# A change to a kernel

A Trainium2 kernel in raw Bass. Each change is traced through the code before it is run; then its result is given, and at the end why.

## The inputs

The reference program's inputs, by name, type and shape:

~~~text
L0_attn_x: float32 [8, 512, 256]
L0_attn_Wq: float32 [256, 1024]
L0_attn_Wk: float32 [256, 1024]
L0_attn_Wv: float32 [256, 1024]
L0_attn_W_pre_th: float32 [16, 16]
L0_attn_W_post_th: float32 [16, 16]
L0_attn_mem_k: float32 [16, 4, 64]
L0_attn_mem_v: float32 [16, 4, 64]
L0_attn_head_scale_params: float32 [1, 16, 1, 1]
L0_attn_Wg: float32 [256, 1024]
L0_attn_bg: float32 [1024]
L0_attn_Wo: float32 [1024, 256]
L0_ffn_cn_w1: float32 [256, 256]
L0_ffn_cn_b1: float32 [256]
L0_ffn_cn_w2: float32 [256, 128]
L0_ffn_cn_b2: float32 [128]
L0_ffn_cn_w3: float32 [128, 64]
L0_ffn_cn_b3: float32 [64]
L0_ffn_cn_w4: float32 [64, 1]
L0_ffn_cn_b4: float32 [1]
L0_ffn_gc_w1: float32 [256, 128]
L0_ffn_gc_b1: float32 [128]
L0_ffn_gc_w2: float32 [128, 64]
L0_ffn_gc_b2: float32 [64]
L0_ffn_gc_w3: float32 [64, 1]
L0_ffn_gc_b3: float32 [1]
L0_ffn_adaptive_range: float32 [1]
~~~

## The kernel

This version passes the check below. Parts that the changes do not touch are left out, as marked.

~~~python
import concourse.bass as bass
from concourse import mybir
import math
from contextlib import ExitStack
F32 = mybir.dt.float32
ALU = mybir.AluOpType
ACT = mybir.ActivationFunctionType
AX = mybir.AxisListType
B, N, D = 8, 512, 256
H, DH, MEM, TOPK = 16, 64, 4, 64
CYCLES = 3
P = 128
TPB = N // P
TILES = B * TPB
IG = 8
GPT = P // IG
GPB = N // IG
PAIRS = H // 2
HD = H * DH
J = N + MEM
SBUFS = 5
LAG = 4
FMAX = float(3.4028234663852886e38)
LN_EPS = 1e-5
QK_SCALE = 10.0
DOWN = 2.0 ** -40
WINDOW = 32
TARGET = 47.5
ROUND = 1.5 * 2.0 ** 23
SUMSQ_LIMIT = 2.0 ** -24
FIRST_TOP = TOPK // IG - 1
def normal_quantile(p):
    lo, hi = -9.0, 9.0
    for _ in range(60):
        mid = (lo + hi) / 2
        lo, hi = (mid, hi) if 0.5 * (1 + math.erf(mid / math.sqrt(2))) < p else (lo, mid)
    return lo
def tiles_of(dram, b):
    return dram[b * N:(b + 1) * N, :].rearrange("(t p) d -> p t d", p=P)
def ffn_phase(nc, tag, X, W, x_dram, out_dram):
    with ExitStack() as c:
        def sb(name, shape):
            return c.enter_context(nc.sbuf_tensor(f"{tag}_{name}", shape, F32))
        def sem(name):
            return c.enter_context(nc.semaphore(f"{tag}_{name}"))
        xn = [sb(f"xn{i}", [P, TPB, D]) for i in range(2)]
        stats = sb("stats", [P, 2, TPB, 6])
        mv = sb("mv", [P, 2, TPB, 2])
        rstd = sb("rstd", [P, 2, TPB])
        ST = sb("state", [P, 2, B, N])
        xsum = sb("xsum", [P, 2, B])
        g1 = sb("g1", [P, B])
        g2 = sb("g2", [64, B])
        gth = sb("gth", [P, B])
        offs = sb("offs", [P, B])
        h1 = [sb(f"h1_{i}", [P, 2, N]) for i in range(2)]
        h2 = [sb(f"h2_{i}", [P, N]) for i in range(2)]
        h3 = [sb(f"h3_{i}", [64, N]) for i in range(2)]
        tf = [sb(f"tf{i}", [P, N]) for i in range(2)]
        cs = sb("cs", [P, N])
        mo = sb("mo", [P, N])
        mp = sb("mp", [P, N])
        bank = [c.enter_context(nc.psum_tensor(f"{tag}_bank{i}", [P, 512], F32)) for i in range(8)]
        x_loaded = sem("x_loaded")
        stats_ready = sem("stats_ready")
        rstd_ready = sem("rstd_ready")
        xn_ready = sem("xn_ready")
        xn_turned = sem("xn_turned")
        state_in = sem("state_in")
        g_mm = sem("g_mm")
        g_act = sem("g_act")
        offs_ready = sem("offs_ready")
        w1_done, w2_done, w3_done, w4_done = (sem(f"w{i}_done") for i in (1, 2, 3, 4))
        h1_ready, h2_ready, h3_ready, tf_ready = (sem(n) for n in ("h1_ready", "h2_ready", "h3_ready", "tf_ready"))
        waited = sem("waited")
        vec = sem("vec")
        upd_done = sem("upd_done")
        back_turned = sem("back_turned")
        x_added = sem("x_added")
        stored = sem("stored")
        block = c.enter_context(nc.Block())
        SKEW = 3
        @block.sync
        def _(sp):
            if x_dram is not None:
                for b in range(B):
                    sp.dma_start(X[:, b * TPB:(b + 1) * TPB, :], tiles_of(x_dram, b)).then_inc(x_loaded, 16)
            for b in range(B):
                sp.wait_ge(x_added, 2 * (b + 1))
                sp.dma_start(tiles_of(out_dram, b), X[:, b * TPB:(b + 1) * TPB, :]).then_inc(stored, 16)
            sp.wait_ge(stored, 16 * B)
        @block.vector
        def _(dve):
            dve.sem_inc(upd_done, B)
            if x_dram is not None:
                dve.wait_ge(x_loaded, 16 * B)
            with dve.Fori(0, B // 2) as r:
                for s in range(2):
                    for t in range(TPB):
                        nc.vector.bn_stats(out=stats[:, s, t, :],
                                           in_=X[:, bass.ds(r * (2 * TPB) + (s * TPB + t), 1), :]).then_inc(vec, 1)
                    dve.wait_ge(vec, r * 16 + 8 * s + 4)
                    dve.sem_inc(waited, 1)
                    for t in range(TPB):
                        last = nc.vector.bn_aggr(out=mv[:, s, t, :], in_=stats[:, s, t, :])
                        last.then_inc(vec, 1)
                    dve.wait_ge(vec, r * 16 + 8 * s + 8)
                    nc.vector.tensor_scalar(mv[:, s, :, 1], mv[:, s, :, 1], LN_EPS, None,
                                            ALU.add).then_inc(stats_ready, 1)
                    dve.wait_ge(rstd_ready, r * 2 + s + 1)
                    dve.wait_ge(xn_turned, r * 2 + s + 1)
                    for t in range(TPB):
                        last = nc.vector.tensor_scalar(
                            xn[s][:, t, :], X[:, bass.ds(r * (2 * TPB) + (s * TPB + t), 1), :],
                            mv[:, s, t, 0:1], rstd[:, s, t:t + 1], ALU.subtract, ALU.mult)
                    last.then_inc(xn_ready, 1)
                    dve.wait_ge(xn_ready, r * 2 + s + 1)
            dve.wait_ge(g_act, 3)
            nc.vector.tensor_scalar(offs[:, :], gth[:, :], W.sgn_ar07[:, 0:1], W.sgn01[:, 0:1], ALU.mult,
                                    ALU.add).then_inc(offs_ready, 1)
            dve.wait_ge(offs_ready, 1)
            with dve.Fori(0, CYCLES) as cyc:
                for b in range(B):
# ... lines 124 to 127 left out
                    dve.wait_ge(upd_done, cyc * B + (B + b))
                    nc.vector.tensor_scalar(cs[:, :], tf[b % 2][:, :], W.sgn_ar03[:, 0:1], offs[:, b:b + 1],
                                            ALU.mult, ALU.add).then_inc(vec, 1)
                    dve.wait_ge(vec, at + 1)
                    nc.vector.tensor_tensor(mo[:, :], cs[:, :], p, ALU.mult).then_inc(vec, 1)
                    nc.vector.tensor_tensor(mp[:, :], cs[:, :], o, ALU.mult).then_inc(vec, 1)
                    dve.wait_ge(vec, at + 3)
                    nc.vector.tensor_tensor(o, o, mo[:, :], ALU.add).then_inc(vec, 1)
# ... lines 136 to 145 left out
        def _(pool):
            with pool.Fori(0, B // 2) as r:
                for s in range(2):
                    pool.wait_ge(stats_ready, r * 2 + s + 1)
                    nc.gpsimd.tensor_tensor(rstd[:, s, :], mv[:, s, :, 1], W.neghalf[:, 0:TPB],
                                            ALU.pow).then_inc(rstd_ready, 1)
# ... lines 152 to 220 left out
        def _(act):
            act.sem_inc(state_in, 4)
            act.sem_inc(tf_ready, 1)
            with act.Fori(0, B // 2) as r:
                for s in range(2):
                    act.wait_ge(xn_turned, r * 2 + s + 3)
                    for half in range(2):
                        nc.scalar.activation(ST[:, half, bass.ds(r * 2 + s, 1), :], bank[2 * s + half][:, :],
                                             ACT.Identity,
                                             accum_out=xsum[:, half, bass.ds(r * 2 + s, 1)]).then_inc(state_in, 1)
            for i, (dst, rows, src, w_bias, scale, func) in enumerate((
                    (g1, P, bank[4], W.gc_b1, 1.0 / N, ACT.Gelu),
                    (g2, 64, bank[5], W.gc_b2, 1.0, ACT.Gelu),
                    (gth, P, bank[6], W.gc_b3h, 0.5, ACT.Tanh))):
                act.wait_ge(g_mm, i + 1)
                nc.scalar.activation(dst[0:rows, :], src[0:rows, 0:B], func, bias=w_bias[0:rows, 0:1],
                                     scale=scale).then_inc(g_act, 1)
            with act.Fori(0, CYCLES) as cyc:
                for k in range(B + SKEW):
                    if k < B:
                        b = k
                        if b >= 2:
                            act.wait_ge(w2_done, cyc * B + (b - 1))
                        for m in range(2):
                            act.wait_ge(w1_done, cyc * (2 * B) + (2 * b + m + 1))
                            nc.scalar.activation(h1[b % 2][:, m, :], bank[2 * (b % 2) + m][:, :], ACT.Gelu,
                                                 bias=W.cn_b1[:, m:m + 1]).then_inc(h1_ready, 1)
                    if 0 <= k - 1 < B:
                        b = k - 1
                        if b >= 2:
                            act.wait_ge(w3_done, cyc * B + (b - 1))
                        act.wait_ge(w2_done, cyc * B + (b + 1))
                        nc.scalar.activation(h2[b % 2][:, :], bank[4][:, :], ACT.Gelu,
                                             bias=W.cn_b2[:, 0:1]).then_inc(h2_ready, 1)
                    if 0 <= k - 2 < B:
                        b = k - 2
                        if b >= 2:
                            act.wait_ge(w4_done, cyc * B + (b - 1))
                        act.wait_ge(w3_done, cyc * B + (b + 1))
                        nc.scalar.activation(h3[b % 2][:, :], bank[5][0:64, :], ACT.Gelu,
                                             bias=W.cn_b3[0:64, 0:1]).then_inc(h3_ready, 1)
                    if 0 <= k - 3 < B:
                        b = k - 3
                        act.wait_ge(upd_done, cyc * B + (B + b - 1))
                        act.wait_ge(w4_done, cyc * B + (b + 1))
                        nc.scalar.activation(tf[b % 2][:, :], bank[6][:, :], ACT.Tanh, bias=W.cn_b4h[:, 0:1],
                                             scale=0.5).then_inc(tf_ready, 1)
class Weights:
    pass
def place_weights(nc, ctx, W):
    def sb(name, shape):
        return ctx.enter_context(nc.sbuf_tensor(name, shape, F32))
    W.cn_w1 = sb("cn_w1", [P, 2, 256])
    W.cn_w2 = sb("cn_w2", [P, 2, P])
    W.cn_w3 = sb("cn_w3", [P, 64])
    W.cn_w4r = sb("cn_w4r", [64, P])
    W.cn_b1 = sb("cn_b1", [P, 2])
    W.cn_b2 = sb("cn_b2", [P, 1])
    W.cn_b3 = sb("cn_b3", [64, 1])
    W.cn_b4h = sb("cn_b4h", [P, 1])
    W.gc_w1 = sb("gc_w1", [P, 2, P])
    W.gc_w2 = sb("gc_w2", [P, 64])
    W.gc_w3r = sb("gc_w3r", [64, P])
    W.gc_b1 = sb("gc_b1", [P, 1])
    W.gc_b2 = sb("gc_b2", [64, 1])
    W.gc_b3h = sb("gc_b3h", [P, 1])
    W.sgn_ar07 = sb("sgn_ar07", [P, 1])
    W.sgn_ar03 = sb("sgn_ar03", [P, 1])
    W.sgn01 = sb("sgn01", [P, 1])
    W.ident = sb("ident", [P, P])
    W.neghalf = sb("neghalf", [P, 32])
    W.Wo = sb("Wo", [P, PAIRS, D])
    W.bgh = sb("bgh", [P, PAIRS])
    W.mixpre = sb("mixpre", [P, P])
    W.mixpost = sb("mixpost", [P, P])
    W.diagmask = sb("diagmask", [P, IG])
    W.diagmask_all = sb("diagmask_all", [P, IG])
    W.half = sb("half", [P, 1])
    W.iotaM = sb("iotaM", [P, WINDOW])
    W.rankM = sb("rankM", [P, 1])
    W.ones = sb("ones", [P, P])
    W.memkT = sb("memkT", [P, H, MEM])
def setup_phase(nc, W, X, a, x1_dram):
    with ExitStack() as c:
        def tmp(name, shape):
            return c.enter_context(nc.sbuf_tensor(name, shape, F32))
        def sem(name):
            return c.enter_context(nc.semaphore(name))
# ... lines 309 to 317 left out
        own = tmp("own", [P, IG])
        iota = tmp("iota", [P, IG])
        row = tmp("row", [P, 1])
        rowi = tmp("rowi", [P, IG])
        mk = tmp("mk", [H * MEM, 2, DH])
# ... lines 323 to 325 left out
        turned = c.enter_context(nc.psum_tensor("turned", [P, H * MEM], F32))
# ... lines 327 to 329 left out
        made = sem("made")
        built = sem("built")
        mk_ss = sem("mk_ss")
        mk_rn = sem("mk_rn")
        mk_n = sem("mk_n")
        mk_t = sem("mk_t")
        block = c.enter_context(nc.Block())
        loads = [
            (W.cn_w1[:, :, :], a["cn_w1"].rearrange("(k p) n -> p k n", p=P)),
            (W.cn_w2[:, :, :], a["cn_w2"].rearrange("(k p) n -> p k n", p=P)),
            (W.cn_w3[:, :], a["cn_w3"]),
            (w4c[0:64, :], a["cn_w4"]),
            (W.cn_b1[:, :], a["cn_b1"].rearrange("(m p) -> p m", p=P)),
            (W.cn_b2[:, :], a["cn_b2"].rearrange("(p o) -> p o", o=1)),
            (W.cn_b3[:, :], a["cn_b3"].rearrange("(p o) -> p o", o=1)),
            (b4c[:, :], bcast(a["cn_b4"], [[0, P], [1, 1]])),
            (W.gc_w1[:, :, :], a["gc_w1"].rearrange("(k p) n -> p k n", p=P)),
            (W.gc_w2[:, :], a["gc_w2"]),
            (g3c[0:64, :], a["gc_w3"]),
            (W.gc_b1[:, :], a["gc_b1"].rearrange("(p o) -> p o", o=1)),
            (W.gc_b2[:, :], a["gc_b2"].rearrange("(p o) -> p o", o=1)),
            (g3b[:, :], bcast(a["gc_b3"], [[0, P], [1, 1]])),
            (arc[:, :], bcast(a["adaptive_range"], [[0, P], [1, 1]])),
            (W.Wo[:, :, :], a["Wo"].rearrange("(q p) n -> p q n", p=P)),
            (bgc[:, :], a["bg"].rearrange("(q p) -> p q", p=P)),
            (hsc[0:64, :], bcast(a["head_scale"], [[0, 64], [2, PAIRS]])),
            (hsc[64:128, :], bcast(a["head_scale"], [[0, 64], [2, PAIRS]], 1)),
            (mk[:, 0, :], a["mem_k"].rearrange("h m d -> (h m) d")),
            (mk[:, 1, :], a["mem_k"].rearrange("h m d -> (h m) d")),
        ]
        for g in range(H):
            loads.append((wpre[IG * g:IG * g + IG, :], bcast(a["W_pre_th"], [[0, IG], [H, H]], g)))
            loads.append((wpost[IG * g:IG * g + IG, :], bcast(a["W_post_th"], [[0, IG], [H, H]], g)))
        @block.sync
        def _(sp):
            with nc.allow_non_contiguous_dma("small constants, once"):
                for dst, src in loads:
                    sp.dma_start(dst, src).then_inc(loaded, 16)
        @block.scalar
        def _(act):
            for b in range(B):
                act.dma_start(X[:, b * TPB:(b + 1) * TPB, :], tiles_of(a["x"], b)).then_inc(x_loaded, 16)
            act.wait_ge(zeroed, 1)
            act.dma_start(x1_dram[TILES * P:(TILES + 1) * P, :], zero_tile[:, :]).then_inc(x_loaded, 16)
            act.wait_ge(x_loaded, 16 * (B + 1))
        @block.gpsimd
        def _(pool):
            made_n = 0
            def link(ins):
                ins.then_inc(made, 1)
                nonlocal made_n
                made_n += 1
                pool.wait_ge(made, made_n)
            link(nc.gpsimd.memset(ones[:, :], 1.0))
            link(nc.gpsimd.memset(W.neghalf[:, :], -0.5))
            link(nc.gpsimd.memset(sgn[0:64, :], 1.0))
            link(nc.gpsimd.memset(sgn[64:128, :], -1.0))
            nc.gpsimd.memset(zero_tile[:, :], 0.0).then_inc(zeroed, 1)
            pool.wait_ge(zeroed, 1)
            for i in range(IG):
                link(nc.gpsimd.memset(iota[:, i:i + 1], float(i)))
            for i in range(WINDOW):
                link(nc.gpsimd.memset(W.iotaM[:, i:i + 1], ROUND + i))
            link(nc.gpsimd.memset(W.half[:, :], 0.5))
            link(nc.gpsimd.memset(W.ident[:, :], 0.0))
            link(nc.gpsimd.affine_select(out=W.ident[:, :], in_=W.ident[:, :], compare_op=ALU.not_equal,
                                         fill=1.0, base=0, pattern=[[-1, P]], channel_multiplier=1))
            pool.wait_ge(mk_ss, 1)
            nc.gpsimd.tensor_tensor(mrn[:, :], mss[:, :], W.neghalf[0:H * MEM, 0:1], ALU.pow).then_inc(mk_rn, 1)
        @block.vector
        def _(dve):
            done = [0]
            def link(ins):
                ins.then_inc(built, 1)
                done[0] += 1
                dve.wait_ge(built, done[0])
            dve.wait_ge(loaded, 16 * len(loads))
            dve.wait_ge(made, IG + WINDOW + 7)
            tt, ts = nc.vector.tensor_tensor, nc.vector.tensor_scalar
            link(tt(mk2[:, :], mk[:, 0, :], mk[:, 0, :], ALU.mult))
            link(nc.vector.reduce_sum(mss[:, :], mk2[:, :], axis=AX.X))
            ts(mss[:, :], mss[:, :], 1e-24, None, ALU.max).then_inc(mk_ss, 1)
            link(ts(W.cn_w4r[:, :], ones[0:64, :], w4c[0:64, 0:1], None, ALU.mult))
            link(ts(W.gc_w3r[:, :], ones[0:64, :], g3c[0:64, 0:1], None, ALU.mult))
            link(ts(W.cn_b4h[:, :], b4c[:, :], 0.5, None, ALU.mult))
            link(ts(W.gc_b3h[:, :], g3b[:, :], 0.5, None, ALU.mult))
            link(ts(W.bgh[:, :], bgc[:, :], 0.5, None, ALU.mult))
            link(ts(W.sgn01[:, :], sgn[:, :], 0.1, None, ALU.mult))
            link(tt(arc[:, :], arc[:, :], sgn[:, :], ALU.mult))
            link(ts(W.sgn_ar07[:, :], arc[:, :], 0.7, None, ALU.mult))
            link(ts(W.sgn_ar03[:, :], arc[:, :], 0.3, None, ALU.mult))
            link(nc.vector.reduce_sum(own[:, :], W.ident[:, :].rearrange("p (k i) -> p i k", i=IG), axis=AX.X))
            link(tt(rowi[:, :], own[:, :], iota[:, :], ALU.mult))
            link(nc.vector.reduce_sum(row[:, :], rowi[:, :], axis=AX.X))
            link(ts(W.diagmask[:, :], iota[:, :], row[:, 0:1], -2.0, ALU.is_gt, ALU.mult))
            link(ts(W.diagmask_all[:, :], iota[:, :], row[:, 0:1], -FMAX, ALU.is_gt, ALU.mult))
            link(ts(future[:, :], row[:, :], -2.0, 63.0 + 2.0 * (IG - 1), ALU.mult, ALU.add))
            link(ts(W.rankM[:, :], future[:, :], ROUND, None, ALU.add))
            link(ts(wpre[:, :], wpre[:, :], QK_SCALE, DOWN, ALU.mult, ALU.mult))
            for w, m in ((wpre, W.mixpre), (wpost, W.mixpost)):
                for h in range(H):
                    last = ts(m[:, h * IG:(h + 1) * IG], own[:, :], w[:, h:h + 1], None, ALU.mult)
                link(last)
            link(ts(hsc[:, :], hsc[:, :], 0.5, None, ALU.mult))
            for q in range(PAIRS):
                last = ts(W.Wo[:, q, :], W.Wo[:, q, :], hsc[:, q:q + 1], None, ALU.mult)
            link(last)
            dve.wait_ge(mk_rn, 1)
            ts(mk[:, :, :], mk[:, :, :], mrn[:, 0:1], None, ALU.mult).then_inc(mk_n, 1)
            dve.wait_ge(mk_t, 1)
            link(nc.vector.tensor_copy(W.memkT[:, :, :], turned[:, :].rearrange("p (h m) -> p h m", m=MEM)))
        @block.tensor
        def _(pe):
            pe.wait_ge(mk_n, 1)
            nc.tensor.transpose(turned[:, :], mk[:, :, :].rearrange("p a d -> p (a d)"),
                                W.ident[0:H * MEM, 0:H * MEM]).then_inc(mk_t, 1)
def group_width(n):
    return n * IG + IG + MEM
def attention_phase(nc, W, a, x_dram, out_dram):
    with ExitStack() as c:
        def sb(name, shape):
            return c.enter_context(nc.sbuf_tensor(name, shape, F32))
        Wq, Wk, Wv, Wg = (sb(n, [P, 2, HD]) for n in ("Wq", "Wk", "Wv", "Wg"))
        KT = sb("KT", [P, PAIRS, J])
        V = sb("V", [P, TPB + 1, HD])
        xnT = [sb(f"xnT{i}", [P, 2, MEM + P]) for i in range(2)]
        Q = sb("Q", [P, GPT, PAIRS, 32])
        gate = [sb(f"gate{i}", [P, PAIRS, P]) for i in range(2)]
        xt = [sb(f"xt{i}", [P, D]) for i in range(TPB)]
        xn = sb("xn", [P, D])
        stats = sb("stats", [P, 6])
        mv = sb("mv", [P, 2])
        rstd = sb("rstd", [P, 1])
        qk = sb("qk", [P, 2, HD])
        qksq = sb("qksq", [P, HD])
        ssq = sb("ssq", [P, 2, H])
        rn = sb("rn", [P, 2, H])
        raw = [sb(f"raw{i}", [P, J]) for i in range(2)]
        S = [sb(f"S{i}", [P, J]) for i in range(SBUFS)]
        lowered = [sb(f"lowered{i}", [P, J]) for i in range(2)]
        work = [sb(f"work{i}", [P, J]) for i in range(2)]
        top = [sb(f"top{i}", [P, TOPK]) for i in range(4)]
        nmax = sb("nmax", [P, 8])
        E = [sb(f"E{i}", [P, J]) for i in range(4)]
        rmax = sb("rmax", [P, 8])
        kth = sb("kth", [P, 8])
        sums = sb("sums", [P, 8])
        sumsq = sb("sumsq", [P, GPB + 1])
        count = sb("count", [P, 8])
        rank = sb("rank", [P, GPB])
        est = sb("est", [P, 8, 4])
        thr = sb("thr", [P, 8])
        picked = sb("picked", [P, WINDOW])
        junk = c.enter_context(nc.sbuf_tensor("junk", [P, J], mybir.dt.bfloat16))
        worst = sb("worst", [P, 2])
        flag = sb("flag", [P, 1])
        again = c.enter_context(nc.sbuf_tensor("again", [P, 1], mybir.dt.int32))
        rsum = sb("rsum", [P, 8])
        rinv = sb("rinv", [P, 8])
        R = [sb(f"R{i}", [P, P]) for i in range(2)]
        PT = sb("PT", [P, TPB + 1, H, P])
        oT = sb("oT", [P, PAIRS, P])
        def bank(name):
            return c.enter_context(nc.psum_tensor(name, [P, 512], F32))
        bankA = bank("bankA")
        bankB = [bank(f"bankB{i}") for i in range(2)]
        bankC = [bank(f"bankC{i}") for i in range(2)]
        bankD = [bank(f"bankD{i}") for i in range(2)]
        bankM = bank("bankM")
        LASTG = GPB - 1
        assert group_width(LASTG) - 512 == MEM and group_width(LASTG - 1) <= 512
        with nc.semaphore("w_loaded") as w_loaded, nc.semaphore("zeroed") as zeroed, \
                nc.semaphore("kmem") as kmem, nc.Block() as block:
            @block.sync
            def _(sp):
                for w, src in ((Wq, a["Wq"]), (Wk, a["Wk"]), (Wv, a["Wv"]), (Wg, a["Wg"])):
                    sp.dma_start(w[:, :, :], src.rearrange("(k p) n -> p k n", p=P)).then_inc(w_loaded, 16)
                sp.wait_ge(w_loaded, 64)
            @block.gpsimd
            def _(pool):
                nc.gpsimd.memset(Q[:, :, :, :], 0.0).then_inc(zeroed, 1)
            @block.vector
            def _(dve):
                mk = W.memkT[:, :, :].rearrange("p (q a) m -> p q a m", a=2)
                nc.vector.tensor_copy(KT[0:64, :, 0:MEM], mk[0:64, :, 0, :]).then_inc(kmem, 1)
                nc.vector.tensor_copy(KT[64:128, :, 0:MEM], mk[64:128, :, 1, :]).then_inc(kmem, 1)
        numbers = []
        def body(mode, b):
            first, fast = mode == "first", mode == "fast"
            with ExitStack() as cs:
                def sem(name):
                    s = cs.enter_context(nc.semaphore(name))
                    numbers.append(s.num)
                    return s
                scored = sem("scored")
                raw_out = sem("raw_out")
                mixed = sem("mixed")
                S_out = sem("S_out")
                masked = sem("masked")
                top_first = sem("top_first")
                nmax_ready = sem("nmax_ready")
                exp_done = sem("exp_done")
                tail_zero = sem("tail_zero")
                E_ready = sem("E_ready")
                R_ready = sem("R_ready")
                turned = sem("turned")
                PT_out = sem("PT_out")
                PT_zero = sem("PT_zero")
                attended = sem("attended")
                gated = sem("gated")
                projected = sem("projected")
                x_added = sem("x_added")
                x_in = [sem(f"x_in{i}") for i in range(TPB)]
                x_out = sem("x_out")
                mv_in = sem("mv_in")
                summed = sem("summed")
                est_chain = sem("est_chain")
                thr_ready = sem("thr_ready")
                lower_done = sem("lower_done")
                count_done = sem("count_done")
                flagged = sem("flagged")
                flag_sum = sem("flag_sum")
                rank_ready = sem("rank_ready")
                picked_done = sem("picked_done")
                tk = sem("tk")
                xn_stats = sem("xn_stats")
                xn_rstd = sem("xn_rstd")
                xn_ready = sem("xn_ready")
                D_full = sem("D_full")
                D_read = [sem(f"D{i}_read") for i in range(2)]
                sq_done = sem("sq_done")
                ssq_done = sem("ssq_done")
                rn_ready = sem("rn_ready")
                qk_ready = sem("qk_ready")
                halo = sem("halo")
                block = cs.enter_context(nc.Block())
                tiles = [TPB] if first else [0, 1, 2, 3, TPB]
                D_uses = []
                for j, t in enumerate(tiles):
                    steps = ["xT", "q0", "q1", "k0", "k1", "v0", "v1", "g0", "g1", "w0", "w1",
                             "qT0", "qT1", "kT0", "kT1"]
                    if t != TPB - 1:
                        steps = [x for x in steps if x[0] != "w"]
                    if t == TPB:
                        steps = [x for x in steps if x[0] != "v"]
                    D_uses += [(j, x) for x in (["v0", "v1"] if t == 0 else steps)]
                def full(j):
                    return j if first else j - 1
                def D_bank(j, step):
                    return 0 if step == "xT" else int(step[-1])
                def D_index(j, step):
                    i = D_uses.index((j, step))
                    k = D_bank(j, step)
                    return i, sum(D_bank(*u) == k for u in D_uses[:i])
                def pe_use(pe, j, step, emit):
                    i, k = D_index(j, step)
                    d = D_bank(j, step)
                    if k:
                        pe.wait_ge(D_read[d], k)
                    emit(bankD[d]).then_inc(D_full, 1)
                def act_use(act, j, step, emit, also=None):
                    i, k = D_index(j, step)
                    d = D_bank(j, step)
                    act.wait_ge(D_full, i + 1)
                    if also:
                        also(bankD[d])
                    emit(bankD[d]).then_inc(D_read[d], 1)
                def wait_read(eng, j, *steps):
                    for step in steps:
                        eng.wait_ge(D_read[D_bank(j, step)], D_index(j, step)[1] + 1)
                def xtile(j):
                    return xt[tiles[j] % TPB]
                def tpar(j):
                    return tiles[j] % 2
                def dve_ln_stats(dve, j):
                    if full(j):
                        dve.wait_ge(xn_ready, full(j))
                    dve.wait_ge(x_in[tiles[j] % TPB], 16)
                    chain(dve, nc.vector.bn_stats(out=stats[:, :], in_=xtile(j)[:, :]))
                    nc.vector.bn_aggr(out=mv[:, :], in_=stats[:, :]).then_inc(tk, 1)
                    chain.n += 1
                    dve.wait_ge(tk, chain.n)
                    nc.vector.tensor_scalar(mv[:, 1:2], mv[:, 1:2], LN_EPS, None, ALU.add).then_inc(xn_stats, 1)
                def dve_ln_apply(dve, j):
                    dve.wait_ge(xn_rstd, full(j) + 1)
                    if full(j):
                        dve.wait_ge(D_full, D_index(j - 1, "xT")[0] + 1)
                    nc.vector.tensor_scalar(xn[:, :], xtile(j)[:, :], mv[:, 0:1], rstd[:, 0:1],
                                            ALU.subtract, ALU.mult).then_inc(xn_ready, 1)
                def dve_ssq(dve, j, i):
# ... lines 620 to 622 left out
                    chain(dve, nc.vector.reduce_sum(ssq[:, i, :], qksq[:, :].rearrange("p (h d) -> p h d", d=DH),
                                                    axis=AX.X))
                    nc.vector.tensor_scalar(ssq[:, i, :], ssq[:, i, :], 1e-24, None, ALU.max).then_inc(ssq_done, 1)
                def pool_rstd(pool, j):
                    pool.wait_ge(xn_stats, full(j) + 1)
                    nc.gpsimd.tensor_tensor(rstd[:, :], mv[:, 1:2], W.neghalf[:, 0:1], ALU.pow).then_inc(xn_rstd, 1)
                def pool_halo(pool, j):
                    dst = xnT[tpar(j)][:, :, 0:MEM]
                    if tiles[j] == TPB:
                        nc.gpsimd.memset(dst, 0.0).then_inc(halo, 1)
                    elif not first and tiles[j] == 1:
                        nc.gpsimd.tensor_copy(dst, xnT[0][:, :, P:P + MEM]).then_inc(halo, 1)
                    else:
# ... lines 636 to 645 left out
                def pe_xT(pe, j):
                    pe.wait_ge(xn_ready, full(j) + 1)
                    if not first and tiles[j] > 1:
                        pe.wait_ge(gated, tiles[j] - 1)
                    def emit(d):
                        for k in range(2):
                            last = nc.tensor.transpose(d[:, k * P:(k + 1) * P], xn[:, k * P:(k + 1) * P], W.ident[:, :])
                        return last
                    pe_use(pe, j, "xT", emit)
                def pe_tokens(pe, j, what, w, cols=slice(MEM, MEM + P), rows=P):
# ... lines 656 to 660 left out
                    for half in range(2):
                        def emit(d):
                            for k in range(2):
                                last = nc.tensor.matmul(d[0:rows, :], x[:, k, cols], w[:, k, half * 512:half * 512 + 512],
                                                        start=k == 0, stop=k == 1)
                            return last
                        pe_use(pe, j, f"{what}{half}", emit)
                def pe_gates(pe, j):
                    x = xnT[tpar(j)]
                    for half in range(2):
                        def emit(d):
                            for q in range(4):
                                for k in range(2):
                                    col = (4 * half + q) * P
                                    last = nc.tensor.matmul(d[:, q * P:(q + 1) * P], Wg[:, k, col:col + P],
                                                            x[:, k, MEM:MEM + P], start=k == 0, stop=k == 1)
                            return last
                        pe_use(pe, j, f"g{half}", emit)
                def pe_turn(pe, j, i, what):
                    pe.wait_ge(qk_ready, 2 * full(j) + i + 1)
                    for half in range(2):
                        def emit(d):
                            for q in range(4):
                                col = (2 * q + half) * P
                                last = nc.tensor.transpose(d[:, q * P:(q + 1) * P], qk[:, i, col:col + P], W.ident[:, :])
                            return last
                        pe_use(pe, j, f"{what}{half}", emit)
                def act_xT(act, j):
# ... lines 689 to 712 left out
                def act_gates(act, j):
                    for half in range(2):
                        def emit(d):
                            for q in range(4):
                                pair = 4 * half + q
                                last = nc.scalar.activation(gate[tpar(j)][:, pair, :], d[:, q * P:(q + 1) * P],
                                                            ACT.Tanh, bias=W.bgh[:, pair:pair + 1], scale=0.5)
                            return last
                        act_use(act, j, f"g{half}", emit)
                def act_qT(act, j):
                    if not first:
                        act.wait_ge(scored, tiles[j] * GPT)
                    for half in range(2):
                        def emit(d):
                            for lo in range(2):
# ... lines 728 to 730 left out
                                last = nc.scalar.copy(dst, d[rows, :].rearrange("p (q g i) -> p q g i", q=4, i=IG))
                            return last
                        act_use(act, j, f"qT{half}", emit)
                def act_kT(act, j):
# ... lines 735 to 741 left out
                def chain(dve, ins):
                    ins.then_inc(tk, 1)
                    chain.n += 1
                    dve.wait_ge(tk, chain.n)
# ... lines 746 to 751 left out
                if first:
                    @block.sync
                    def _(sp):
                        sp.dma_start(xt[0][:, :], x_dram[0:P, :] if b is None else x_dram[bass.ds(b * N, P), :]).then_inc(x_in[0], 16)
                        sp.wait_ge(x_in[0], 16)
                    @block.vector
                    def _(dve):
                        dve_ln_stats(dve, 0)
                        dve_ln_apply(dve, 0)
                        dve_ssq(dve, 0, 0)
                        dve_ssq(dve, 0, 1)
                    @block.gpsimd
                    def _(pool):
                        pool_halo(pool, 0)
                        pool_rstd(pool, 0)
                        pool_norm(pool, 0, 0)
                        pool_norm(pool, 0, 1)
                    @block.tensor
                    def _(pe):
                        pe_xT(pe, 0)
                        pe_tokens(pe, 0, "q", Wq)
                        pe_tokens(pe, 0, "k", Wk)
                        pe_gates(pe, 0)
                        pe_turn(pe, 0, 0, "qT")
                        pe_turn(pe, 0, 1, "kT")
                    @block.scalar
                    def _(act):
                        act_xT(act, 0)
                        act_qk(act, 0, 0, "q")
                        act_qk(act, 0, 1, "k")
                        act_gates(act, 0)
                        act_qT(act, 0)
                        act_kT(act, 0)
                    return
                def wide(n):
                    return min(group_width(n), 512)
                def tile_of(n):
                    return n // GPT
                def pe_scores(pe, n):
                    t, g = divmod(n, GPT)
# ... lines 792 to 820 left out
                def pe_turn_group(pe, n):
                    t, g = divmod(n, GPT)
                    pe.wait_ge(R_ready, n + 1)
                    pe.wait_ge(tail_zero, 4 * t + min(g, 3) + 1)
                    if n >= 2:
                        pe.wait_ge(PT_out, n - 1)
# ... lines 827 to 866 left out
                def _(pe):
                    for n in range(-1, GPB + LAG):
                        t, g = divmod(n, GPT)
                        if 0 <= n < GPB:
                            pe_mix(pe, n)
                        if n + 1 < GPB:
                            pe_scores(pe, n + 1)
                        if n >= LAG:
                            pe_turn_group(pe, n - LAG)
                        if g == 3 and t > 0:
                            pe_attend(pe, t - 1)
                        if g == 6 and t:
                            pe_project(pe, t - 1)
                        if n == 1:
                            pe_tokens(pe, 0, "v", Wv, slice(0, P))
                        if 0 <= n < GPB:
                            if g == 8:
                                pe_xT(pe, t + 1)
                            if g == 9:
                                pe_tokens(pe, t + 1, "q", Wq)
                            if g == 10:
                                pe_tokens(pe, t + 1, "k", Wk)
                            if g == 11 and t < TPB - 1:
                                pe_tokens(pe, t + 1, "v", Wv, slice(0, P))
                            if g == 12:
                                pe_gates(pe, t + 1)
                                if t == TPB - 2:
                                    pe_tokens(pe, t + 1, "w", Wv, slice(P, P + MEM), MEM)
                            if g == 14:
                                pe_turn(pe, t + 1, 0, "qT")
                                pe_turn(pe, t + 1, 1, "kT")
                    pe_project(pe, TPB - 1)
                    if fast:
                        pe.wait_ge(flagged, 1)
                        nc.tensor.matmul(bankM[:, 0:1], W.ones[:, :], flag[:, :], start=True, stop=True) \
                            .then_inc(flag_sum, 1)
# ... lines 903 to 910 left out
                def act_S(act, n):
# ... lines 912 to 915 left out
                    if ranked:
# ... lines 917 to 929 left out
                        nc.scalar.activation(S[n % SBUFS][:, 0:wide(n)], bankB[n % 2][:, 0:wide(n)], ACT.Identity,
                                             accum_out=sums[:, n % 8:n % 8 + 1]).then_inc(S_out, 1)
                        return
                    last = nc.scalar.copy(S[n % SBUFS][:, 0:wide(n)], bankB[n % 2][:, 0:wide(n)])
                    if n == LASTG:
                        last = nc.scalar.copy(S[n % SBUFS][:, 512:J], bankM[:, MEM:2 * MEM])
                    last.then_inc(S_out, 1)
                def act_exp(act, n):
# ... lines 938 to 941 left out
                    nc.scalar.activation(E[n % 4][:, 0:w], S[n % SBUFS][:, 0:w], ACT.Exp,
                                         bias=nmax[:, n % 8:n % 8 + 1], scale=1.0 / DOWN).then_inc(exp_done, 1)
                def act_count(act, n):
                    act.wait_ge(lower_done, n + 1 - FIRST_TOP)
                    act.wait_ge(summed, min(n + 3, GPB) - FIRST_TOP + (n + 2 >= LASTG))
                    if n > FIRST_TOP:
                        act.wait_ge(count_done, n - FIRST_TOP)
# ... lines 949 to 966 left out
                def _(act):
                    for n in range(-1, GPB + LAG):
                        t, g = divmod(n, GPT)
                        if 0 <= n < GPB:
                            act_S(act, n)
                        if n + 1 < GPB:
                            act_raw(act, n + 1)
                        if 0 <= n - 2 < GPB:
                            act_exp(act, n - 2)
                        if n >= LAG:
                            act_PT(act, n - LAG)
                        if fast and FIRST_TOP <= n - 2 < GPB:
                            act_count(act, n - 2)
                        if n == 1:
                            act_v(act, 0, "v")
                        if 0 <= n < GPB:
                            if g == 8:
                                act_xT(act, t + 1)
                            if g == 9:
                                act_qk(act, t + 1, 0, "q")
                            if g == 10:
                                act_qk(act, t + 1, 1, "k")
                            if g == 11 and t < TPB - 1:
                                act_v(act, t + 1, "v")
                            if g == 12:
                                act_gates(act, t + 1)
                                if t == TPB - 2:
                                    act_v(act, t + 1, "w", MEM)
                            if g == 14:
                                act_qT(act, t + 1)
                                act_kT(act, t + 1)
                def pool_threshold(pool, n):
                    k = n % 8
                    step = 4 * (n - FIRST_TOP)
                    visible = n * IG + MEM + (IG + 1) / 2
                    z = normal_quantile(1 - TARGET / visible)
                    inv = 1.0 / wide(n)
                    mean, msq, var, dev = (est[:, k, i:i + 1] for i in range(4))
# ... lines 1005 to 1019 left out
                def _(pool):
                    for n0 in range(0, GPB + LAG, 2):
                        t, g = divmod(n0, GPT)
                        both = (n0, n0 + 1)
                        if n0 >= LAG:
                            for m in (n0 - LAG, n0 + 1 - LAG):
                                pool.wait_ge(E_ready, m + 1)
                                if m >= 2:
                                    pool.wait_ge(turned, m - 1)
                                nc.gpsimd.tensor_scalar(R[m % 2][:, :], W.mixpost[:, :], rinv[:, m % 8:m % 8 + 1],
                                                        1.0, ALU.mult, ALU.mult).then_inc(R_ready, 1)
                        if 0 <= n0 - 2 < GPB:
                            m = n0 - 2
                            cols = slice(m % 8, m % 8 + 2)
                            pool.wait_ge(top_first, m + 2)
                            if m >= 8:
                                pool.wait_ge(exp_done, m - 6)
                            nc.gpsimd.tensor_scalar(nmax[:, cols], rmax[:, cols], -1.0, 1.0 / DOWN, ALU.mult,
                                                    ALU.mult).then_inc(nmax_ready, 2)
                        if n0 >= GPB:
                            continue
                        for n in both:
                            pool.wait_ge(S_out, n + 1)
                            w = group_width(n)
                            mask = W.diagmask if fast else W.diagmask_all
                            nc.gpsimd.tensor_tensor(S[n % SBUFS][:, w - IG:w], S[n % SBUFS][:, w - IG:w], mask[:, :],
                                                    ALU.add).then_inc(masked, 1)
                            if fast and n >= FIRST_TOP:
                                pool_threshold(pool, n)
                        if g < 4:
                            for n in both:
                                if n >= 4:
                                    pool.wait_ge(turned, n - 3)
                                nc.gpsimd.memset(E[n % 4][:, group_width(n):(t + 1) * P], 0.0).then_inc(tail_zero, 1)
                        if g == 4:
                            pool_rstd(pool, t + 1)
                            pool_halo(pool, t + 1)
                        if g == 6:
                            if t:
                                pool.wait_ge(attended, t)
                            nc.gpsimd.memset(PT[0:MEM, t + 1, :, 0:P - IG], 0.0).then_inc(PT_zero, 1)
                        if g == 10:
                            pool_norm(pool, t + 1, 0)
                        if g == 12:
                            pool_norm(pool, t + 1, 1)
                @block.sync
                def _(sp):
                    sync_memory(sp, 0)
                    for t in range(1, TPB):
                        sp.dma_start(xt[t][:, :], x_dram[bass.ds(b * N + t * P, P), :]).then_inc(x_in[t], 16)
                    for t in range(TPB):
                        sp.wait_ge(x_added, t + 1)
                        sp.dma_start(out_dram[bass.ds(b * N + t * P, P), :], xt[t][:, :]).then_inc(x_out, 16)
                        if t == 0:
                            sp.wait_ge(x_out, 16)
                            sp.dma_start(xt[0][:, :], x_dram[bass.ds(b * N + N, P), :]).then_inc(x_in[0], 16)
                    sp.wait_ge(x_out, 16 * TPB)
                @block.vector
                def _(dve):
# ... lines 1079 to 1096 left out
                    def top_pair(n0):
# ... lines 1098 to 1106 left out
                        if fast:
                            for n in ranked:
                                w = group_width(n)
                                dve.wait_ge(thr_ready, n + 1 - FIRST_TOP)
                                if n - 2 >= FIRST_TOP:
                                    dve.wait_ge(count_done, n - 1 - FIRST_TOP)
                                nc.vector.scalar_tensor_tensor(
                                    out=lowered[n % 2][:, 0:w], in0=S[n % SBUFS][:, 0:w],
                                    scalar=thr[:, n % 8:n % 8 + 1], in1=S[n % SBUFS][:, 0:w], op0=ALU.is_ge,
                                    op1=ALU.subtract, reverse1=True).then_inc(lower_done, 1)
                        rounds = (WINDOW if fast else TOPK) // 8
                        for r in range(rounds):
                            for n in ranked:
                                src = work[n % 2] if r else lowered[n % 2] if fast else S[n % SBUFS]
                                if n in dep:
                                    dve.wait_ge(tk, dep[n])
                                elif fast:
                                    dve.wait_ge(lower_done, n + 1 - FIRST_TOP)
                                step(nc.vector.max(top[n % 4][:, 8 * r:8 * r + 8], src[:, 0:group_width(n)]), n, dep)
                            if r < rounds - 1:
                                for n in ranked:
                                    src = work[n % 2] if r else lowered[n % 2] if fast else S[n % SBUFS]
                                    w = group_width(n)
                                    dve.wait_ge(tk, dep[n])
                                    step(nc.vector.match_replace(
                                        out=work[n % 2][:, 0:w], in_to_replace=top[n % 4][:, 8 * r:8 * r + 8],
                                        in_values=src[:, 0:w], imm_value=-FMAX), n, dep)
                        if fast and ranked:
                            cols = slice(ranked[0] % 8, ranked[-1] % 8 + 1)
                            dve.wait_ge(count_done, ranked[-1] + 1 - FIRST_TOP)
                            nc.vector.tensor_scalar(rank[:, ranked[0]:ranked[-1] + 1], count[:, cols],
                                                    W.rankM[:, 0:1], None, ALU.add).then_inc(rank_ready, len(ranked))
                            for n in ranked:
                                dve.wait_ge(rank_ready, n + 1 - FIRST_TOP)
                                dve.wait_ge(tk, dep[n])
                                if n > FIRST_TOP:
                                    dve.wait_ge(picked_done, n - FIRST_TOP)
                                nc.vector.scalar_tensor_tensor(
                                    out=picked[:, :], in0=W.iotaM[:, :], scalar=rank[:, n:n + 1],
                                    in1=top[n % 4][:, 0:WINDOW], op0=ALU.is_equal, op1=ALU.mult,
                                    accum_out=kth[:, n % 8:n % 8 + 1]).then_inc(picked_done, 1)
                        for n in both:
                            w = group_width(n)
                            dve.wait_ge(exp_done, n + 1)
                            if n >= 8:
                                dve.wait_ge(R_ready, n - 7)
                            if n not in ranked:
                                limit = -1.0 if fast else -FMAX
                            elif fast:
                                dve.wait_ge(picked_done, n + 1 - FIRST_TOP)
                                limit = kth[:, n % 8:n % 8 + 1]
                            else:
                                dve.wait_ge(tk, dep[n])
                                limit = top[n % 4][:, TOPK - 1:TOPK]
                            step(nc.vector.scalar_tensor_tensor(
                                out=E[n % 4][:, 0:w], in0=S[n % SBUFS][:, 0:w], scalar=limit, in1=E[n % 4][:, 0:w],
                                op0=ALU.is_ge, op1=ALU.mult, accum_out=rsum[:, n % 8:n % 8 + 1]), n, dep)
                        for n in both:
                            dve.wait_ge(tk, dep[n])
                            nc.vector.reciprocal(rinv[:, n % 8:n % 8 + 1], rsum[:, n % 8:n % 8 + 1]).then_inc(E_ready, 1)
                    chain.n = 0
                    for n0 in range(0, GPB, 2):
                        t, g = divmod(n0, GPT)
                        top_pair(n0)
                        if g == 0:
                            dve_ln_stats(dve, t + 1)
                        if g == 2 and t:
                            gate_tile(t - 1)
                        if g == 4:
                            dve_ln_apply(dve, t + 1)
                        if g == 6:
                            if t:
                                residual(t - 1)
                            dve_ssq(dve, t + 1, 0)
                        if g == 8:
                            dve_ssq(dve, t + 1, 1)
                    gate_tile(TPB - 1)
                    residual(TPB - 1)
                    if fast:
                        middle = (WINDOW - 1) / 2
                        off = rank[:, FIRST_TOP:GPB]
                        chain(dve, nc.vector.tensor_scalar(off, off, -ROUND, -middle, ALU.add, ALU.add))
                        chain(dve, nc.vector.tensor_tensor(off, off, off, ALU.mult))
                        chain(dve, nc.vector.reduce_max(worst[:, 0:1], off, axis=AX.X))
                        chain(dve, nc.vector.reduce_max(worst[:, 1:2], sumsq[:, FIRST_TOP:GPB + 1], axis=AX.X))
                        chain(dve, nc.vector.tensor_scalar(flag[:, :], worst[:, 1:2], SUMSQ_LIMIT, None, ALU.is_gt))
                        nc.vector.scalar_tensor_tensor(out=flag[:, :], in0=worst[:, 0:1], scalar=(middle + 0.1) ** 2,
                                                       in1=flag[:, :], op0=ALU.is_gt, op1=ALU.max) \
                            .then_inc(flagged, 1)
                        dve.wait_ge(flag_sum, 1)
                        nc.vector.tensor_scalar(again[:, :], bankM[:, 0:1], 0.5, None, ALU.is_gt).then_inc(tk, 1)
        def clear():
            with nc.Block() as block:
                @block.gpsimd
                def _(pool):
                    pool.sem_clear(range(min(numbers), max(numbers) + 1))
            numbers.clear()
        body("first", None)
        clear()
        with nc.Fori(0, B) as b:
            body("fast", b)
            clear()
            need = nc.values_load(again[0:1, 0:1], min_val=0, max_val=1)
            with nc.If(need > 0):
                body("first", b)
                clear()
                body("slow", b)
                clear()
def bcast(ap, pattern, offset=0):
    return bass.AP(tensor=ap.tensor, offset=ap.offset + offset, ap=pattern)
def build(nc, a, out):
    x1_dram = nc.dram_tensor("x1", ((TILES + 1) * P, D), F32, kind="Internal").ap()
    x2_dram = nc.dram_tensor("x2", (TILES * P, D), F32, kind="Internal").ap()
    rows = "b n d -> (b n) d"
    with ExitStack() as ctx:
        W = Weights()
        place_weights(nc, ctx, W)
        with nc.sbuf_tensor("X_first", [P, TILES, D], F32) as X:
            setup_phase(nc, W, X, {**a, "x": a["x"].rearrange(rows)}, x1_dram)
            ffn_phase(nc, "ffn1", X, W, None, x1_dram)
        attention_phase(nc, W, a, x1_dram, x2_dram)
        with nc.sbuf_tensor("X_last", [P, TILES, D], F32) as X:
            ffn_phase(nc, "ffn2", X, W, x2_dram, out.rearrange(rows))
NAMES = {'x': 'L0_attn_x', 'Wq': 'L0_attn_Wq', 'Wk': 'L0_attn_Wk', 'Wv': 'L0_attn_Wv', 'Wg': 'L0_attn_Wg',
         'bg': 'L0_attn_bg', 'Wo': 'L0_attn_Wo', 'W_pre_th': 'L0_attn_W_pre_th',
         'W_post_th': 'L0_attn_W_post_th', 'mem_k': 'L0_attn_mem_k', 'mem_v': 'L0_attn_mem_v',
         'head_scale': 'L0_attn_head_scale_params', 'adaptive_range': 'L0_ffn_adaptive_range',
         **{f'cn_{k}{i}': f'L0_ffn_cn_{k}{i}' for k in 'wb' for i in (1, 2, 3, 4)},
         **{f'gc_{k}{i}': f'L0_ffn_gc_{k}{i}' for k in 'wb' for i in (1, 2, 3)}}
class Inputs:
    pass
def kernel(**inputs):
    import numpy as _np
    import concourse.bacc as _bacc
    from concourse import mybir as _mybir
    from concourse.bass_utils import run_bass_kernel_spmd as _run
    nc = _bacc.Bacc("TRN2", target_bir_lowering=False, num_devices=1)
    arrays, aps = {}, {}
    for short, name in NAMES.items():
        arr = _np.ascontiguousarray(inputs[name])
        arrays[f"in_{name}_dram"] = arr
        aps[short] = nc.dram_tensor(f"in_{name}_dram", arr.shape, _mybir.dt.from_np(arr.dtype),
                                    kind="ExternalInput").ap()
    out = nc.dram_tensor("out_0_dram", (B, N, D), _mybir.dt.float32, kind="ExternalOutput").ap()
    build(nc, aps, out)
    r = _run(nc, [arrays], core_ids=[0])
    return r.results[0]["out_0_dram"]
~~~

## The check

Each version is built for the chip and then run in the instruction-level simulator with its race detector on. The run must end, and the outputs must be finite and agree with the reference within bounds. A version can fail by a data race, a semaphore race, a deadlock, NaN or inf, wrong values, a read of memory that it has not written, or a refusal by the build. The simulator fills memory that was never written with NaN and refuses most reads of bytes that still belong to an earlier tile.

## Change 1, to the kernel above

~~~diff
--- before.py
+++ after.py
@@ -25,7 +25,7 @@
 QK_SCALE = 10.0
 DOWN = 2.0 ** -40
 WINDOW = 32
-TARGET = 47.5
+TARGET = 20.0
 ROUND = 1.5 * 2.0 ** 23
 SUMSQ_LIMIT = 2.0 ** -24
 FIRST_TOP = TOPK // IG - 1
@@ -513,14 +513,14 @@
                 mk = W.memkT[:, :, :].rearrange("p (q a) m -> p q a m", a=2)
                 nc.vector.tensor_copy(KT[0:64, :, 0:MEM], mk[0:64, :, 0, :]).then_inc(kmem, 1)
                 nc.vector.tensor_copy(KT[64:128, :, 0:MEM], mk[64:128, :, 1, :]).then_inc(kmem, 1)
-        numbers = []
+        counters = {}
         def body(mode, b):
             first, fast = mode == "first", mode == "fast"
             with ExitStack() as cs:
                 def sem(name):
-                    s = cs.enter_context(nc.semaphore(name))
-                    numbers.append(s.num)
-                    return s
+                    if name not in counters:
+                        counters[name] = c.enter_context(nc.semaphore(name))
+                    return counters[name]
                 scored = sem("scored")
                 raw_out = sem("raw_out")
                 mixed = sem("mixed")
@@ -1199,8 +1199,9 @@
             with nc.Block() as block:
                 @block.gpsimd
                 def _(pool):
-                    pool.sem_clear(range(min(numbers), max(numbers) + 1))
-            numbers.clear()
+                    numbers = sorted(s.num for s in counters.values())
+                    assert numbers == list(range(numbers[0], numbers[-1] + 1))
+                    pool.sem_clear(range(numbers[0], numbers[-1] + 1))
         body("first", None)
         clear()
         with nc.Fori(0, B) as b:
~~~

### Trace

**Step 1. The diff, hunk by hunk.**
- Hunk 1: `TARGET` goes from 47.5 to 20.0. In the printed code only `pool_threshold` reads it, in `z = normal_quantile(1 - TARGET / visible)`. It touches the values of `thr`, and through them `lowered`, `count`, `rank`, `kth`, `flag`, `again`.
- Hunk 2: `numbers = []` becomes `counters = {}`. `sem(name)` now allocates a semaphore once, in stack `c` of `attention_phase`, and returns the same one to later bodies.
- Hunk 3: `clear()` takes its range from `counters`, asserts that it has no gap, and no longer empties the list.

**Step 2. What TARGET does to the threshold numerically.**
The smallest ranked group is n = FIRST_TOP = 64 // 8 - 1 = 7. There `visible` = 56 + 4 + 4.5 = 64.5, so p = 1 - 20/64.5 = 0.690; it was 0.264. At n = 63, `visible` = 504 + 8.5 = 512.5 and p = 0.961. Both lie inside (0, 1), so the bisection ends with a finite z. No shape or instruction changes. The arithmetic on `est` is partly left out.

**Step 3. What the fast body does with fewer elements above the threshold.**
`lowered` is in1 minus (S >= thr): elements above the threshold drop by 1, which is huge against scores scaled by 2^-40. The next 32 values are taken as `top`, and `rank` points at the 64th overall. With 47.5 above, the index is about 63 - 47.5 = 15.5, which is `middle`. With 20 above it is about 43, outside 0..31. Does an index outside read out of bounds? No address comes from it: `op0=ALU.is_equal` against `iotaM` simply matches nothing, and `accum_out=kth` becomes 0.

**Step 4. Can that give inf on the way?**
With kth = 0 the row keeps E where S >= 0. `rsum` would be zero only if no visible score in the row is at least 0. A ranked row sees 61 or more keys, and the scores are mixed products of normalised vectors, so a row with none is very unlikely. Masked positions carry -2 and drop out. `reciprocal` is then finite. Enough candidates also exist: 61 - 20 = 41, more than the window of 32.

**Step 5. Is the miss detected?**
`off` is (rank - ROUND - 15.5) squared. At index 43 it is about 756. The limit is (15.6) squared = 243.4, so the final `is_gt` gives flag = 1. The `W.ones` matmul sums the flag over partitions into `bankM[:, 0:1]`, `again` becomes 1, and `need > 0` holds. The fast answer is therefore wrong but not final: `body("first", b)` and `body("slow", b)` run, for practically every b.

**Step 6. Does the rerun start from sound state?**
The fast body ended by preparing batch b+1's tile 0 in `xt[0]`, `xnT[0]`, `Q`, `gate[0]`, `KT`. Body "first" with b reloads `x_dram[bass.ds(b * N, P), :]` into `xt[0]` and repeats norm, q, k, gates and turns for tile 0. The source `x1_dram` is never overwritten by attention, because the output goes to `x2_dram`. The slow body then reloads tiles 1..3, recomputes v for j = 0 at n == 1, and rewrites the same rows of `out_dram`. The fast body's sync queue had waited `x_out` for 16 * TPB = 64, so the earlier stores had landed. At its end slow again prepares tile 0 of b+1. For b = 7 the rows are 4096..4223, present in `x1` with (TILES + 1) * P = 4224 rows and zeroed in setup.

**Step 7. The slow selection.**
The mask is `diagmask_all` with -FMAX, so no score outranks it downward. There are 64 // 8 = 8 rounds of `max` over `S` and `work`. The first row at n = 7 sees 61 keys, so its 64th value is -FMAX and is_ge passes everything. Does a masked place then add weight? The exponential's argument is -FMAX times 2^40, which is -inf, and the Trainium skill's ScalarE page gives exp of -inf as 0. Its E is 0. For n < 7 `limit = -FMAX` behaves alike. `top` is not used as `lowered`; `thr_ready`, `count_done` and `picked_done` waits all sit under `fast`, so no wait for a skipped producer is seen in the printed lines. `top_first`, `act_S` and `step` are partly left out.

**Step 8. Semaphore values across bodies.**
All `sem(...)` calls precede `if first: ... return`, so `body("first", None)` creates the full set outside the loop. `x_in` adds `x_in0`..`x_in3`, distinct keys, and `D0_read`, `D1_read` likewise. First trip: "first" leaves `x_in0` = 16 and D counts; `clear()` zeroes them; "fast" starts from 0 and ends with `x_in0` = 16 again, and is cleared. Inside the `If`, "first" and "slow" are each followed by `clear()`. If the branch were skipped, the state at the loop end would still be zero from the clear after fast. Middle and last trips see the same.

**Step 9. Is the clear ordered with waits?**
It sits in its own `nc.Block()` after the body's block has closed, as its position was before the change. The block boundaries separate the engines, and sharing one semaphore between bodies adds no increment inside another body. Unfinished DMAs could still increment: the sync queue of "first" waits `x_in[0]`, fast and slow wait `x_out` 64, and loads to `xt[1..3]` and `xt[0]` are waited by `dve_ln_stats`. The `sync_memory` lines are left out.

**Step 10. Held semaphores and the assert.**
The printed names are about 60, against 256 in hardware, and setup and ffn ones are released by their stacks. Could a gap trip the assert? Allocation is consecutive within the one first call, with only `w_loaded`, `zeroed`, `kmem` taken and released before it in `attention_phase`. The body's `Block()` is entered after the last printed `sem`. A gap would need an odd allocator order, which no printed line shows.

**Step 11. Names.**
`numbers` survives only as a local in `clear`, and the old `numbers.append` and `numbers.clear()` are both gone. `counters` is defined before `body`, and `c` is open throughout all bodies. No undefined name remains.

**Step 12. Weighing.**
The riskiest effect is that nearly every batch now depends on the fallback, with wrong fast values in `x2`. It is closed by `with nc.If(need > 0):`, which rebuilds tile 0 and overwrites every row, with clears between bodies. The leftover doubt is the unseen slow-path lines and the allocator assert. The forecast is a slower kernel that passes.

Verdict before the run: it passes the check (chance of passing: 82 in 100).

### Result

The version produced NaN or inf.

~~~text
NonfiniteError: dt.float32@S0_set:[[516, 128], [1, 12]]_scaled_and_biased has 448 nonfinite elements, 29.166666666666668%
~~~

## Trying a fix

The message names a [1, 12] view of `S0_set` with row pitch J = 516, scaled and biased. `group_width(0)` is 12, and eight rows mask 7+6+...+0 = 28 places; times 16 heads that is 448, or 448/1536 = 29.17%. In slow mode the mask is `W.diagmask_all`, -FMAX, and `act_exp` multiplies it by 1/DOWN = 2^40, giving -inf before the exponential. Step 7 saw this but relied on the exponential's result. `TARGET = 20.0` set it off by sending the batch to the slow body. The repair must keep the masked argument finite and below every score. `W.diagmask`, -2.0, already does so in fast mode. Changing the mask repairs the fallback itself; restoring TARGET would only hide it. The other -FMAX values, `limit` and `imm_value`, never reach the scaled exponential.

~~~diff
--- before.py
+++ after.py
@@ -1042,5 +1042,5 @@
                             pool.wait_ge(S_out, n + 1)
                             w = group_width(n)
-                            mask = W.diagmask if fast else W.diagmask_all
+                            mask = W.diagmask
                             nc.gpsimd.tensor_tensor(S[n % SBUFS][:, w - IG:w], S[n % SBUFS][:, w - IG:w], mask[:, :],
                                                     ALU.add).then_inc(masked, 1)
~~~

The masked argument becomes about -2^41, finite, and its exponential is 0. Scores scaled by 2^-40 stay far above -2, so the 64th maximum is unchanged except where fewer than 64 keys are visible; there -2 passes all keys and masked weights stay 0. No count or space changes. The doubt is the rest of the slow body, partly unseen, and a later fast row whose sum is zero with kth = 0. Passing is likelier than not. Chance of passing: 73 in 100.

The patched version passed the check.

The run confirms that the slow body passes once its masked argument is finite; it was not run on a chip. The patch cures the overflow and keeps `TARGET = 20.0` and the shared semaphores. It gives up the separate, much lower slow mask, and leaves `W.diagmask_all` built but unread. Its line in `setup_phase`, given a constant of smaller magnitude, was another place to mend. The feared zero row sum did not show.

## Why change 1 failed

The rule comes from the message: under this check a nonfinite result of the scale and bias is refused, even where the function's own result would be finite. The same mask line stands in the kernel before the change; the likely protection there was that 47.5 never raised the flag. On a chip the Trainium skill's page "ScalarE: Activation LUTs" gives exp of -Inf after the affine as 0, measured, so only the checker objects. The patch thus removes the infinite value that the check refuses, not a fault that a chip is known to meet.

The trace in hindsight. Step 7 went wrong: it wrote down the -inf argument, then closed on the chip's result, "Its E is 0". It assumed that a finite output settles the matter, although the check lists NaN or inf as a failure of its own, beside the demand for finite outputs. The scale `1.0 / DOWN` and the mask `-FMAX` were both printed, so the fault could be seen before the run.

Step 12 then named the fallback as riskiest and closed it with `with nc.If(need > 0):`, the line that leads to the failure.

Step 10 counted "about 60" semaphores. The printed `sem(...)` calls of `body` make 45: 39 single names, four `x_in` and two `D` ones. Its conclusion stands.

Step 5 was right that the fallback would be entered; that it happens for practically every b is not shown by the message. The patched version keeps the shared semaphores and passes, so no second fault is seen there.

To carry over. When a change makes a formerly idle fallback run, compute its mask constants through the activation's scale and bias in fp32. Under this checker an infinite result of an activation's scale and bias fails even if exp would turn it into 0.
